# A change to a kernel

A Trainium2 kernel in raw Bass. Each change is traced through the code before it is run; then its result is given, and at the end why.

## The inputs

From the reference program:

~~~python
kernel_name = 'mk_dlrm_tower_d1_rec_r8_418a2e'
~~~

The reference program's inputs, by name, type and shape:

~~~text
dense_ctx: float32 [2048, 16]
ids: int32 [2048, 32]
tbl_0: float32 [1000, 16]
tbl_1: float32 [125000, 16]
tbl_2: float32 [12500, 16]
tbl_3: float32 [1000, 16]
tbl_4: float32 [1000, 16]
tbl_5: float32 [1250, 16]
tbl_6: float32 [125000, 16]
tbl_7: float32 [125000, 16]
tbl_8: float32 [12500, 16]
tbl_9: float32 [1000, 16]
tbl_10: float32 [125000, 16]
tbl_11: float32 [12500, 16]
tbl_12: float32 [1250, 16]
tbl_13: float32 [12500, 16]
tbl_14: float32 [1250, 16]
tbl_15: float32 [125000, 16]
tbl_16: float32 [1250, 16]
tbl_17: float32 [12500, 16]
tbl_18: float32 [1000, 16]
tbl_19: float32 [1250, 16]
tbl_20: float32 [1000, 16]
tbl_21: float32 [1000, 16]
tbl_22: float32 [12500, 16]
tbl_23: float32 [125000, 16]
tbl_24: float32 [12500, 16]
tbl_25: float32 [12500, 16]
tbl_26: float32 [125000, 16]
tbl_27: float32 [1000, 16]
tbl_28: float32 [12500, 16]
tbl_29: float32 [1250, 16]
tbl_30: float32 [1000, 16]
tbl_31: float32 [1250, 16]
W_top1: float32 [208, 512]
b_top1: float32 [512]
W_top2: float32 [512, 256]
b_top2: float32 [256]
W_top3: float32 [256, 1]
L0_rec_W0: float32 [32, 32, 64]
L0_rec_W1: float32 [32, 64, 64]
L0_rec_W2: float32 [32, 64, 64]
~~~

## The kernel

This version passes the check below. Lines that stand in the diff are not repeated here, as marked.

~~~python
from contextlib import ExitStack
import concourse.bass as bass
from concourse import mybir
import numpy as np
ALU = mybir.AluOpType
ACT = mybir.ActivationFunctionType
AX_X = mybir.AxisListType.X
F32 = mybir.dt.float32
I32 = mybir.dt.int32
P = 128
FIELDS = 32
DIM = 16
K = 64
BATCH = 2048
Q = P // FIELDS
SB = 64
STEPS = BATCH // SB
COLS = SB * DIM
BLK = COLS // 2
XI = COLS // Q // DIM
TILES = BATCH // P
C0 = 5
CP = C0 - 1
CL = FIELDS * K // P
NT = CL // 2
NA = CP
# ... lines 27 to 47 stand in the diff
    if layer == 1:
        return max(0, 2 * CD * s - CD)
    return min(2 * CD * (s + 1), 2 * CD * STEPS - CD)
def pool_from(s, layer):
    if layer == 1:
        return max(0, 2 * s - 1)
    return min(2 * s + 2, 2 * STEPS - 1)
def build_kernel(nc, ids, table, first_row, dense_t, w0_mh, w0_hm, w1, w2, w_top1, b_top1, w_top2,
                 b_top2, w_top3, scratch, y):
    with ExitStack() as ctx:
        def sb(name, shape, dt=F32):
            return ctx.enter_context(nc.sbuf_tensor(name, shape, dt))
        def psum(name, shape, dt=F32):
            return ctx.enter_context(nc.psum_tensor(name, shape, dt))
        def sem(name):
            return ctx.enter_context(nc.semaphore(name))
        ids_s = sb("ids_s", [P, STEPS * XI], I32)
        first_s = sb("first_s", [P, 1], I32)
        x_rows = sb("x_rows", [P, 2, XI * DIM])
        spread = sb("spread", [P, 3, NT, COLS])
        q_tile = sb("q_tile", [P, COLS])
        p_dve = sb("p_dve", [P, RING, COLS])
        p_pool = sb("p_pool", [P, COLS])
        x_s = sb("x_s", [P, 2, COLS])
        p_l0 = sb("p_l0", [P, C0, COLS])
        out_l = sb("out_l", [P, 3, BLK])
        z = sb("z", [P, 2, 3, 2, SB // 2])
        z_all = sb("z_all", [P, 2, P])
        h1 = sb("h1", [P, H1 // P, P])
        h2 = sb("h2", [P, H2 // P, P])
        y_row = sb("y_row", [1, P])
        w0_b = sb("w0_b", [P, CP, K])
        w0_s = sb("w0_s", [P, C0, K])
        w1_s = sb("w1_s", [P, CL, K])
        w2_s = sb("w2_s", [P, CL, K])
        wt1 = sb("wt1", [P, 2, H1])
        wt2 = sb("wt2", [P, H1 // P, H2])
        wt3 = sb("wt3", [P, H2 // P])
        bt1 = sb("bt1", [P, H1 // P])
        bt2 = sb("bt2", [P, H2 // P])
        acc0 = psum("acc0", [P, BLK])
        acc1 = [psum(f"acc1_{u}", [P, BLK]) for u in range(2)]
        acc2 = psum("acc2", [P, BLK])
        xa = psum("xa", [P, COLS])
        xb = psum("xb", [P, COLS])
        ids_loaded = sem("ids_loaded")
        ids_rest_loaded = sem("ids_rest_loaded")
        w_loaded = sem("w_loaded")
        ids_ready = sem("ids_ready")
        w0_ready = sem("w0_ready")
# ... lines 98 to 107 stand in the diff
        dve_used = sem("dve_used")
        pool_made = sem("pool_made")
        pool_used = sem("pool_used")
        x1s_ready = sem("x1s_ready")
        x2s_ready = sem("x2s_ready")
        x1a_ready = sem("x1a_ready")
        x1b_ready = sem("x1b_ready")
        x2a_ready = sem("x2a_ready")
        x2b_ready = sem("x2b_ready")
        out_ready = [sem(f"out{n}_ready") for n in range(3)]
        z_made = [sem(f"z{n}_made") for n in range(3)]
        z_moved = sem("z_moved")
        dense_loaded = sem("dense_loaded")
        mlp_made = sem("mlp_made")
        mlp_done = sem("mlp_done")
        y_stored = sem("y_stored")
        CONSTS = [
            (w0_s[:, 0:CP, :], w0_mh[0:CP * P].rearrange("(c p) k -> p c k", p=P)),
            (w0_b[:], w0_hm.rearrange("(c p) k -> p c k", p=P)),
            (w0_s[0:FIELDS, CP, :], w0_mh[CP * P:]),
            (w1_s[:], w1.rearrange("(c p) k -> p c k", p=P)),
            (w2_s[:], w2.rearrange("(c p) k -> p c k", p=P)),
            (wt2[:], w_top2.rearrange("(c p) n -> p c n", p=P)),
            (wt3[:], w_top3), (bt1[:], b_top1), (bt2[:], b_top2),
            (wt1[:, 0, :], w_top1[0:P]), (wt1[0:TOP, 1, :], w_top1[P:]),
        ]
# ... lines 134 to 171 stand in the diff
            sp.dma_start(ids_s[:, 0:FIRST_IDS], ids[:, 0:FIRST_IDS]).then_inc(ids_loaded, 16)
            sp.dma_start(first_s[:], first_row).then_inc(ids_loaded, 16)
# ... lines 174 to 194 stand in the diff
                s, i = divmod(n, XI)
                if n == 0:
                    pool.wait_ge(ids_ready, 1)
# ... lines 198 to 214 stand in the diff
                n = pool_from(s, layer)
                pool.wait_ge(x1s_ready if layer == 1 else x2s_ready, s + 1)
                if layer == 1:
                    pool.wait_ge(b_loaded[s % 3], 16 * Q * (s // 3 + 1))
                if n > 0:
                    pool.wait_ge(pool_used, n)
                nc.gpsimd.tensor_tensor(p_pool[:], spread[:, s % 3, POOL_CHUNK, :], x_s[:, layer - 1, :],
                                        ALU.mult).then_inc(pool_made, 1)
# ... lines 223 to 252 stand in the diff
                    for q in range(Q):
                        last = nc.scalar.activation(
                            xb[q * FIELDS:(q + 1) * FIELDS, b * BLK:(b + 1) * BLK],
                            hi if q % 2 == 0 else lo, ACT.Relu)
                last.then_inc(signal, 1)
            def relu_s(acc, layer, signal):
                for b in range(2):
                    for to in 0, K:
                        last = nc.scalar.activation(x_s[to:to + K, layer - 1, b * BLK:(b + 1) * BLK],
# ... lines 262 to 279 stand in the diff
                relu_s(acc0, 1, x1s_ready)
            def out_0(s):
                if s > 0:
                    act.wait_ge(z_made[0], s)
                nc.scalar.activation(out_l[:, 0, :], acc0[:], ACT.Relu).then_inc(out_ready[0], 1)
            def x1_b(s):
                if s == 1:
                    act.wait_ge(dve_made, CD)
                if s >= 2:
                    act.wait_ge(dve_made, dve_from(s - 2, 2) + CD)
# ... lines 290 to 295 stand in the diff
                    act.wait_ge(dve_made, dve_from(s - 1, 2) + POOL_CHUNK)
                relu_a(acc1[s % 2], x2a_ready)
            def x2_b(s):
                if s + 1 < STEPS:
                    act.wait_ge(dve_made, dve_from(s + 1, 1) + CD)
                else:
                    act.wait_ge(dve_made, dve_from(s - 1, 2) + CD)
                relu_b(acc1[s % 2], x2b_ready)
            def x2_s(s):
                if s > 0:
                    act.wait_ge(pool_made, pool_from(s - 1, 2) + 1)
                relu_s(acc1[s % 2], 2, x2s_ready)
            def out_1(s):
                if s > 0:
                    act.wait_ge(z_made[1], s)
                nc.scalar.activation(out_l[:, 1, :], acc1[s % 2][:], ACT.Relu).then_inc(out_ready[1], 1)
            def out_2(s):
                act.wait_ge(dve_used, dve_from(s, 2) + CD)
                if s > 0:
                    act.wait_ge(z_made[2], s)
                nc.scalar.activation(out_l[:, 2, :], acc2[:], ACT.Relu).then_inc(out_ready[2], 1)
            def move_sums(t, to, k, n):
                to_cols = z_all[to:to + K, k, :].rearrange("p (u b i) -> p b u i", u=2, b=2)
                for b in range(2):
                    last = nc.scalar.activation(to_cols[:, b], z[b * K:(b + 1) * K, t % 2, n], ACT.Copy)
                return last
            def move_z01(t):
                act.wait_ge(z_made[0], 2 * (t + 1))
                move_sums(t, 0, 0, 0)
                act.wait_ge(z_made[1], 2 * (t + 1))
                move_sums(t, K, 0, 1)
            def move_z2(t):
                act.wait_ge(z_made[2], 2 * (t + 1))
                move_sums(t, 0, 1, 2).then_inc(z_moved, 1)
            def load_dense(t):
                act.dma_start(z_all[K:TOP, 1, :], dense_t[:, t * P:(t + 1) * P]).then_inc(dense_loaded, 16)
            def mlp1(t):
                act.wait_ge(mlp_made, 3 * t + 1)
                for n in range(H1 // P):
                    last = nc.scalar.activation(h1[:, n, :], acc0[:, n * P:(n + 1) * P], ACT.Relu,
                                                bias=bt1[:, n:n + 1])
                last.then_inc(mlp_done, 1)
                if t + 1 < TILES:
                    load_dense(t + 1)
            def mlp2(t):
                act.wait_ge(mlp_made, 3 * t + 2)
                for n in range(H2 // P):
                    last = nc.scalar.activation(h2[:, n, :], acc0[:, n * P:(n + 1) * P], ACT.Relu,
                                                bias=bt2[:, n:n + 1])
                last.then_inc(mlp_done, 1)
            def mlp3(t):
                act.wait_ge(mlp_made, 3 * t + 3)
                if t > 0:
                    act.wait_ge(y_stored, 16 * t)
                nc.scalar.activation(y_row[:], acc0[0:1, 0:P], ACT.Copy).then_inc(mlp_done, 1)
# ... lines 351 to 358 stand in the diff
            for s in range(STEPS):
                t = s // 2 - 2
                even = s % 2 == 0
                x1_b(s)
                if s >= 2:
# ... lines 364 to 370 stand in the diff
                if t >= 0 and not even:
# ... lines 372 to 383 stand in the diff
                    x1_a(s + 1)
                    x1_s(s + 1)
# ... lines 386 to 393 stand in the diff
            mlp3(TILES - 2)
            move_z01(TILES - 1)
            out_2(STEPS - 1)
            move_z2(TILES - 1)
            mlp1(TILES - 1)
            mlp2(TILES - 1)
            mlp3(TILES - 1)
            act.wait_ge(y_stored, 16 * TILES)
        @block.vector
        def _(dve):
            def over(x, n):
                return x.rearrange("p (o n) -> p o n", o=1).broadcast_to([P, n, x.shape[1]])
            def products(s, layer, c, n):
                i = dve_from(s, layer) + dve_slot(c)
                if i + n > RING:
                    dve.wait_ge(dve_used, i + n - RING)
                to, tile = i % RING, c % NT
                x = xa if c < NT else xb
                nc.vector.tensor_tensor(p_dve[:, to:to + n, :], spread[:, s % 3, tile:tile + n, :],
                                        over(x[:], n), ALU.mult).then_inc(dve_made, n)
            def layer1(s, c, n):
                if c == 0:
                    dve.wait_ge(x1a_ready, s + 1)
                    dve.wait_ge(a_loaded[s % 3], 16 * Q * (s // 3 + 1))
                if c <= NA < c + n:
                    dve.wait_ge(b_loaded[s % 3], 16 * Q * (s // 3 + 1))
                if c == NT:
                    dve.wait_ge(x1b_ready, s + 1)
                products(s, 1, c, n)
            def layer2(s, c, n):
                if c == 0:
                    dve.wait_ge(x2a_ready, s + 1)
                if c == NT:
                    dve.wait_ge(x2b_ready, s + 1)
                products(s, 2, c, n)
            def sums(s, n):
                if s % 2 == 0 and s >= 4:
                    dve.wait_ge(z_moved, s // 2 - 1)
                dve.wait_ge(out_ready[n], s + 1)
# ... lines 433 to 448 stand in the diff
            dve.wait_ge(ids_rest_loaded, 16)
            nc.vector.tensor_tensor(ids_s[:, FIRST_IDS:], ids_s[:, FIRST_IDS:],
                                    first_s[:].broadcast_to([P, STEPS * XI - FIRST_IDS]),
                                    ALU.add).then_inc(ids_ready, 1)
            dve.wait_ge(w_loaded, LOADED)
            for part in (w0_s[:, 0:CP - 1, :], w0_b[:, 0:CP - 1, :]), \
# ... lines 455 to 476 stand in the diff
                if c == CL - 2:
                    sums(STEPS - 1, 1)
                layer2(STEPS - 1, c, n)
            sums(STEPS - 1, 2)
        @block.tensor
        def _(pe):
            def contract(acc, w, prod, start, stop):
                for b in range(2):
                    last = nc.tensor.matmul(acc[b * K:(b + 1) * K, :], w,
                                            prod[:, b * BLK:(b + 1) * BLK], start=start, stop=stop)
                return last
# ... lines 488 to 516 stand in the diff
                if c != POOL_CHUNK:
                    i = dve_from(s, 2) + dve_slot(c)
# ... lines 519 to 525 stand in the diff
            def mlp1(t):
                pe.wait_ge(z_moved, t + 1)
                pe.wait_ge(dense_loaded, 16 * (t + 1))
                pe.wait_ge(x1b_ready, min(2 * t + 5, STEPS))
                pe.wait_ge(out_ready[0], min(2 * t + 5, STEPS))
                if t > 0:
                    pe.wait_ge(mlp_done, 3 * t)
                for n in range(H1 // P):
                    cols = slice(n * P, (n + 1) * P)
                    nc.tensor.matmul(acc0[:, cols], wt1[:, 0, cols], z_all[:, 0, :],
                                     start=True, stop=False)
                    last = nc.tensor.matmul(acc0[:, cols], wt1[0:TOP, 1, cols], z_all[0:TOP, 1, :],
                                            start=False, stop=True)
                last.then_inc(mlp_made, 1)
            def mlp2(t):
                pe.wait_ge(mlp_done, 3 * t + 1)
                pe.wait_ge(x1b_ready, min(2 * t + 6, STEPS))
                pe.wait_ge(out_ready[0], min(2 * t + 6, STEPS))
                for n in range(H2 // P):
                    cols = slice(n * P, (n + 1) * P)
                    for k in range(H1 // P):
                        last = nc.tensor.matmul(acc0[:, cols], wt2[:, k, cols], h1[:, k, :],
                                                start=(k == 0), stop=(k == H1 // P - 1))
                last.then_inc(mlp_made, 1)
            def mlp3(t):
                pe.wait_ge(mlp_done, 3 * t + 2)
                for k in range(H2 // P):
                    last = nc.tensor.matmul(acc0[0:1, 0:P], wt3[:, k:k + 1], h2[:, k, :],
                                            start=(k == 0), stop=(k == H2 // P - 1))
# ... lines 555 to 561 stand in the diff
                for c in range(CL):
                    layer1(s, c)
                    if t >= 0 and even and c == MLP1_AFTER:
                        mlp1(t)
                    if t >= 0 and not even and c == MLP2_AFTER:
# ... lines 567 to 574 stand in the diff
                        if c == (L0_AFTER if s > 1 else L0_OF_2_AFTER) and s + 1 < STEPS:
                            layer0(s + 1, 3 * t + (1 if even else 3))
                        if s + 1 == STEPS and c == LATE_MLP1_AFTER:
                            mlp1(TILES - 2)
                        if s + 1 == STEPS and c == LATE_MLP2_AFTER:
                            mlp2(TILES - 2)
            for c in range(CL):
# ... lines 582 to 589 stand in the diff
    m = np.concatenate([m, np.arange(FIELDS)])
    return m, (m + np.concatenate([delta + 1, np.zeros(FIELDS, int)])) % FIELDS
def layer_rows():
    c, p = np.divmod(np.arange(CL * P), P)
    m = (p % FIELDS + Q * (c % NT) + p // FIELDS + 1) % FIELDS
    h = (p + FIELDS * (c // NT)) % K
    return m * K + h
def kernel(**inputs):
    import concourse.bacc as bacc
    from concourse.bass_utils import run_bass_kernel_spmd
    raw = {k: np.asarray(v) for k, v in inputs.items()}
    m, h = pairs()
# ... lines 602 to 609 stand in the diff
        w2=raw["L0_rec_W2"].reshape(FIELDS * K, K)[layer_rows()],
        w_top1=raw["W_top1"], b_top1=raw["b_top1"].reshape(H1 // P, P).T,
        w_top2=raw["W_top2"], b_top2=raw["b_top2"].reshape(H2 // P, P).T,
        w_top3=raw["W_top3"].reshape(H2 // P, P).T,
    )
    arrays = {f"in_{k}": np.ascontiguousarray(v) for k, v in arrays.items()}
    nc = bacc.Bacc("TRN2", target_bir_lowering=False, num_devices=1)
    aps = {k[3:]: nc.dram_tensor(k, v.shape, mybir.dt.from_np(v.dtype), kind="ExternalInput").ap()
           for k, v in arrays.items()}
    y = nc.dram_tensor("y", (1, BATCH), F32, kind="ExternalOutput").ap()
    scratch = nc.dram_tensor("x0_of_steps", (STEPS, 2 * FIELDS, COLS), F32, kind="Internal").ap()
    build_kernel(nc, scratch=scratch, y=y, **aps)
    result = run_bass_kernel_spmd(nc, [arrays], core_ids=[0])
    return result.results[0]["y"].reshape(BATCH, 1)
~~~

## The check

Each version is built for the chip and then run in the instruction-level simulator with its race detector on. The run must end, and the outputs must be finite and agree with the reference within bounds. A version can fail by a data race, a semaphore race, a deadlock, NaN or inf, wrong values, a read of memory that it has not written, or a refusal by the build. The simulator fills memory that was never written with NaN and refuses most reads of bytes that still belong to an earlier tile. The race detector takes semaphore waits and drains, with what follows from them, as order. Queue order serves between TensorE's matmuls and transposes, except in the row-tile case below; on another engine it does not order a compute instruction's write after an earlier compute instruction's read, whatever the distance. It also counts as data races, when nothing orders them, two engines on one PSUM bank and 32-partition quadrant, reads included; two matmuls from different row tiles of one tiling mode into one bank and quadrant; and two Pool instructions in which different Q7 cores both read or both write the same 16 partitions, the cores being counted from each operand's start partition. A wait on an engine's compute instruction covers its earlier compute instructions. Most reads of SBUF or PSUM bytes last written under another tensor's name are refused, padding included.

## Change 1, to the kernel above

~~~diff
--- before.py
+++ after.py
@@ -27,21 +27,32 @@
 POOL_CHUNK = NT - 1
 CD = CL - 1
 RING = 10
+SP_QUADS, ACT_QUADS = (0, 1), (2, 3)
 H1, H2 = 512, 256
 DENSE = 16
 TOP = K + DENSE
 GROUPS_L1 = [(0, 3), (3, 2), (5, 2), (8, 3), (11, 3), (14, 2)]
 GROUPS_L2 = [(0, 2), (2, 3), (5, 2), (8, 3), (11, 1), (12, 2), (14, 2)]
+GROUPS_LAST = [(0, 2), (2, 3), (5, 2), (8, 3), (11, 1), (12, 2), (14, 1), (15, 1)]
 A_USED = CD - (NT - NA)
 POOL_AFTER_L1, POOL_AFTER_L2 = 9, 11
+POOL_AFTER_L1_OF_0, POOL_AFTER_L2_OF_0 = 5, 14
 L0_AFTER = 3
-L0_OF_1_AFTER = 13
-L0_OF_2_AFTER = 9
+L0_OF_1_AFTER = 10, 13
+L0_OF_2_AFTER = 7
 GATHERED_BEFORE, THEN = 44, 4
 MLP1_AFTER, MLP2_AFTER, MLP3_AFTER = 5, 5, 13
-LATE_MLP1_AFTER, LATE_MLP2_AFTER, LATE_MLP3_AFTER = 10, 14, 3
+BUSY_BEFORE, BUSY_BETWEEN, BUSY_BEHIND = 4, 9, 6
+BUSY_AT_END = 4, 2, 1
+LATE_MLP1_AFTER, LATE_MLP2_AFTER, LATE_MLP3_AFTER = 6, 12, 1
 def gathers_before(s):
     return min(GATHERED_BEFORE + XI * s, XI * STEPS)
+def stored(s):
+    return 32 * (s + 3)
+def l0_by_dve(s):
+    return min(2 * CP * (s + 1), 5 * CP)
+def l0_by_pool(s):
+    return CP * (s - 1) - CP // 2
 def dve_slot(c):
     return c if c < POOL_CHUNK else c - 1
 def dve_from(s, layer):
@@ -98,10 +109,13 @@
         gathered = [sem(f"gathered{u}") for u in range(2)]
         x_stored = sem("x_stored")
         q_loaded = sem("q_loaded")
-        half_a_loaded = [sem(f"half_a{s}_loaded") for s in range(2)]
+        half_gathered = [[sem(f"half{b}_of_step{s}_gathered") for b in range(2)] for s in range(2)]
+        half_q_loaded = [[sem(f"half{b}_of_step{s}_q_loaded") for b in range(2)] for s in range(2)]
+        half_a_loaded = [[sem(f"half{b}_of_step{s}_a_loaded") for b in range(2)] for s in range(2)]
         a_loaded = [sem(f"a_loaded{u}") for u in range(3)]
         b_loaded = [sem(f"b_loaded{u}") for u in range(3)]
         l0_made = sem("l0_made")
+        l0_made_by_dve = sem("l0_made_by_dve")
         squares_made = sem("squares_made")
         l0_used = sem("l0_used")
         dve_made = sem("dve_made")
@@ -134,38 +148,60 @@
         LOADED = 16 * len(CONSTS)
         FIRST_IDS = 2 * XI
         block = ctx.enter_context(nc.Block())
+        def load_tiles_by(engine, s, first_tile, n, quads, signal):
+            for q in quads:
+                o = Q * first_tile + q + 1
+                first = scratch[s, o:o + 1, :]
+                src = bass.AP(first.tensor, first.offset, [[COLS, FIELDS], [Q * COLS, n], [1, COLS]])
+                engine.dma_start(spread[q * FIELDS:(q + 1) * FIELDS, s % 3, first_tile:first_tile + n, :],
+                                 src).then_inc(signal, 16)
+        def load_half_by(engine, s, b, quads):
+            cols = slice(b * BLK, (b + 1) * BLK)
+            for q in quads:
+                engine.dma_start(q_tile[q * FIELDS:(q + 1) * FIELDS, cols],
+                                 scratch[s, 0:FIELDS, cols]).then_inc(half_q_loaded[s][b], 16)
+            for i, n, signal in ((0, NA, half_a_loaded[s][0]),) if b == 0 else \
+                    ((0, NA // 2, half_a_loaded[s][1]), (NA // 2, NA - NA // 2, a_loaded[s])):
+                for q in quads:
+                    o = Q * i + q + 1
+                    first = scratch[s, o:o + 1, cols]
+                    src = bass.AP(first.tensor, first.offset, [[COLS, FIELDS], [Q * COLS, n], [1, BLK]])
+                    engine.dma_start(spread[q * FIELDS:(q + 1) * FIELDS, s, i:i + n, cols],
+                                     src).then_inc(signal, 16)
         @block.sync
         def _(sp):
+            def store_half(s, b):
+                sp.wait_ge(half_gathered[s][b], 16 * XI // 2)
+                n = XI // 2 * DIM
+                for first in 0, FIELDS:
+                    dst = scratch[s, first:first + FIELDS, b * BLK:(b + 1) * BLK].rearrange(
+                        "m (j n) -> m j n", j=Q)
+                    sp.dma_start(dst, x_rows[:, s, b * n:(b + 1) * n]).then_inc(x_stored, 16)
             def store_x(s):
-                sp.wait_ge(gathered[s % 2], 16 * XI * (s // 2 + 1))
+                sp.wait_ge(gathered[s % 2], 16 * XI * (s // 2))
                 for first in 0, FIELDS:
                     dst = scratch[s, first:first + FIELDS, :].rearrange("m (j n) -> (m j) n", j=Q)
                     sp.dma_start(dst, x_rows[:, s % 2, :]).then_inc(x_stored, 16)
-            def load_tiles(s, first_tile, n, signal):
-                for q in range(Q):
-                    o = Q * first_tile + q + 1
-                    first = scratch[s, o:o + 1, :]
-                    src = bass.AP(first.tensor, first.offset, [[COLS, FIELDS], [Q * COLS, n], [1, COLS]])
-                    sp.dma_start(spread[q * FIELDS:(q + 1) * FIELDS, s % 3, first_tile:first_tile + n, :],
-                                 src).then_inc(signal, 16)
+            def load_half(s, b, quads):
+                load_half_by(sp, s, b, quads)
             def load_a(s):
                 if s >= 3:
                     sp.wait_ge(dve_made, dve_from(s - 3, 2) + A_USED)
-                sp.wait_ge(x_stored, 32 * (s + 1))
-                if s < 2:
-                    load_tiles(s, 0, NA // 2, half_a_loaded[s])
-                    load_tiles(s, NA // 2, NA - NA // 2, a_loaded[s])
-                else:
-                    load_tiles(s, 0, NA, a_loaded[s % 3])
-            def load_b(s):
+                sp.wait_ge(x_stored, stored(s))
+                load_tiles_by(sp, s, 0, NA, range(Q), a_loaded[s % 3])
+            def load_b(s, quads):
                 if s >= 3:
                     sp.wait_ge(dve_made, dve_from(s - 3, 2) + CD)
                     sp.wait_ge(pool_made, pool_from(s - 3, 2) + 1)
-                load_tiles(s, NA, NT - NA, b_loaded[s % 3])
+                load_tiles_by(sp, s, NA, NT - NA, quads, b_loaded[s % 3])
+            def q_is_free(s):
+                if s >= 1:
+                    sp.wait_ge(l0_made_by_dve, l0_by_dve(s - 1))
+                    sp.wait_ge(squares_made, 2 * s)
+                if s >= 3:
+                    sp.wait_ge(l0_made, l0_by_pool(s - 1))
             def load_q(s):
-                if s >= 1:
-                    sp.wait_ge(l0_made, CP * s)
-                    sp.wait_ge(squares_made, s)
+                q_is_free(s)
                 for q in range(Q):
                     sp.dma_start(q_tile[q * FIELDS:(q + 1) * FIELDS, :],
                                  scratch[s, 0:FIELDS, :]).then_inc(q_loaded, 16)
@@ -174,21 +210,29 @@
             sp.dma_start(ids_s[:, FIRST_IDS:], ids[:, FIRST_IDS:]).then_inc(ids_rest_loaded, 16)
             for dst, src in CONSTS:
                 sp.dma_start(dst, src).then_inc(w_loaded, 16)
-            store_x(0)
-            sp.wait_ge(x_stored, 32)
-            load_q(0)
-            load_a(0)
-            load_b(0)
-            store_x(1)
-            sp.wait_ge(x_stored, 64)
-            load_q(1)
-            load_a(1)
-            for s in range(STEPS - 1):
-                load_b(s + 1)
-                if s + 2 < STEPS:
-                    store_x(s + 2)
-                    load_a(s + 2)
-                    load_q(s + 2)
+            for b in range(2):
+                store_half(0, b)
+                sp.wait_ge(x_stored, 32 * (b + 1))
+                load_half(0, b, SP_QUADS)
+            load_b(0, SP_QUADS)
+            store_half(1, 0)
+            sp.wait_ge(x_stored, 96)
+            q_is_free(1)
+            load_half(1, 0, range(Q))
+            store_half(1, 1)
+            sp.wait_ge(x_stored, 128)
+            load_half(1, 1, SP_QUADS)
+            load_b(1, SP_QUADS)
+            store_x(2)
+            sp.wait_ge(x_stored, stored(2))
+            load_q(2)
+            load_a(2)
+            for s in range(2, STEPS):
+                load_b(s, range(Q))
+                if s + 1 < STEPS:
+                    store_x(s + 1)
+                    load_a(s + 1)
+                    load_q(s + 1)
         @block.gpsimd
         def _(pool):
             def gather(n):
@@ -198,17 +242,17 @@
                 if n == FIRST_IDS:
                     pool.wait_ge(ids_ready, 2)
                 if i == 0 and s >= 2:
-                    pool.wait_ge(x_stored, 32 * (s - 1))
+                    pool.wait_ge(x_stored, stored(s - 2) if s >= 4 else 64 * (s - 1))
                 nc.gpsimd.indirect_dma_start(
                     out=x_rows[:, s % 2, i * DIM:(i + 1) * DIM], out_offset=None, in_=table,
                     in_offset=bass.IndirectOffsetOnAxis(ap=ids_s[:, n:n + 1], axis=0),
-                ).then_inc(gathered[s % 2], 16)
+                ).then_inc(half_gathered[s][i * 2 // XI] if s < 2 else gathered[s % 2], 16)
             def first_layer_products(s):
-                pool.wait_ge(q_loaded, 16 * Q * (s + 1))
+                pool.wait_ge(q_loaded, 16 * Q * (s - 1))
                 pool.wait_ge(a_loaded[s % 3], 16 * Q * (s // 3 + 1))
-                pool.wait_ge(l0_used, C0 * s)
+                pool.wait_ge(l0_used, 2 * s)
                 q = q_tile[:].rearrange("p (o n) -> p o n", o=1).broadcast_to([P, 2, COLS])
-                for c in 0, 2:
+                for c in (0, 2) if s > 2 else (2,):
                     nc.gpsimd.tensor_tensor(p_l0[:, c:c + 2, :], spread[:, s % 3, c:c + 2, :],
                                             q, ALU.mult).then_inc(l0_made, 2)
             def product(s, layer):
@@ -223,30 +267,31 @@
             def gathers(first, end):
                 for n in range(min(first, XI * STEPS), min(end, XI * STEPS)):
                     gather(n)
-            gathers(0, 2 * XI)
+            gathers(0, 3 * XI)
             product(0, 1)
-            gathers(2 * XI, 3 * XI)
             product(1, 1)
             gathers(3 * XI, gathers_before(1))
             for s in range(1, STEPS):
                 n = gathers_before(s)
                 if s + 1 < STEPS:
                     first_layer_products(s + 1)
-                gathers(n, n + THEN)
+                if s > 1:
+                    gathers(n, n + THEN)
                 product(s - 1, 2)
-                gathers(n + THEN, n + 2 * THEN)
+                gathers(n + THEN if s > 1 else n, n + 2 * THEN if s > 1 else n + THEN)
                 if s + 1 < STEPS:
                     product(s + 1, 1)
-                gathers(n + 2 * THEN, n + XI)
+                gathers(n + 2 * THEN if s > 1 else n + THEN, n + XI)
             product(STEPS - 1, 2)
         @block.scalar
         def _(act):
-            def relu_a(acc, signal):
-                for b in range(2):
+            def relu_a(acc, signal, halves=range(2)):
+                for b in halves:
                     for to in 0, K:
                         last = nc.scalar.activation(xa[to:to + K, b * BLK:(b + 1) * BLK],
                                                     acc[b * K:(b + 1) * K, :], ACT.Relu)
-                last.then_inc(signal, 1)
+                if halves[-1] == 1:
+                    last.then_inc(signal, 1)
             def relu_b(acc, signal):
                 for b in range(2):
                     lo, hi = acc[b * K:b * K + FIELDS, :], acc[b * K + FIELDS:(b + 1) * K, :]
@@ -262,18 +307,29 @@
                                                     acc[b * K:(b + 1) * K, :], ACT.Relu)
                 last.then_inc(signal, 1)
             def squares(s):
-                act.wait_ge(q_loaded, 16 * Q * (s + 1))
+                act.wait_ge(q_loaded, 16 * Q * (s - 1))
+                act.wait_ge(l0_used, 2 * s)
+                nc.scalar.activation(p_l0[0:FIELDS, CP, :], q_tile[0:FIELDS, :],
+                                     ACT.Square).then_inc(squares_made, 2)
+            def half_squares(s, b):
+                act.wait_ge(half_q_loaded[s][b], 16 * Q)
                 if s > 0:
-                    act.wait_ge(l0_used, C0 * s)
-                nc.scalar.activation(p_l0[0:FIELDS, CP, :], q_tile[0:FIELDS, :],
+                    act.wait_ge(l0_used, 2 * s)
+                cols = slice(b * BLK, (b + 1) * BLK)
+                nc.scalar.activation(p_l0[0:FIELDS, CP, cols], q_tile[0:FIELDS, cols],
                                      ACT.Square).then_inc(squares_made, 1)
             def x1_a(s):
-                act.wait_ge(l0_used, C0 * (s + 1))
                 if s == 1:
                     act.wait_ge(dve_made, POOL_CHUNK)
                 if s >= 2:
                     act.wait_ge(dve_made, dve_from(s - 2, 2) + POOL_CHUNK)
-                relu_a(acc0, x1a_ready)
+                if s < 2:
+                    for b in range(2):
+                        act.wait_ge(l0_used, 2 * s + b + 1)
+                        relu_a(acc0, x1a_ready, [b])
+                else:
+                    act.wait_ge(l0_used, 2 * (s + 1))
+                    relu_a(acc0, x1a_ready)
             def x1_s(s):
                 if s > 0:
                     act.wait_ge(pool_made, pool_from(s - 1, 1) + 1)
@@ -290,6 +346,8 @@
                 relu_b(acc0, x1b_ready)
             def x2_a(s):
                 act.wait_ge(dve_used, dve_from(s, 1) + CD)
+                if s == 0:
+                    act.wait_ge(pool_used, 1)
                 if s + 1 < STEPS:
                     act.wait_ge(dve_made, dve_from(s + 1, 1) + POOL_CHUNK)
                 else:
@@ -351,8 +409,13 @@
                 act.wait_ge(mlp_done, 3 * t + 3)
                 act.dma_start(y[:, t * P:(t + 1) * P], y_row[:]).then_inc(y_stored, 16)
             load_dense(0)
+            for b in range(2):
+                act.wait_ge(x_stored, 32 * (b + 1))
+                load_half_by(act, 0, b, ACT_QUADS)
+                if b == 1:
+                    load_tiles_by(act, 0, NA, NT - NA, ACT_QUADS, b_loaded[0])
+                half_squares(0, b)
             act.wait_ge(w_loaded, LOADED)
-            squares(0)
             x1_a(0)
             x1_s(0)
             out_0(0)
@@ -364,7 +427,13 @@
                     out_2(s - 2)
                 if s >= 1:
                     x2_a(s - 1)
-                if s + 1 < STEPS:
+                if s == 0:
+                    half_squares(1, 0)
+                    act.wait_ge(x_stored, 128)
+                    load_half_by(act, 1, 1, ACT_QUADS)
+                    load_tiles_by(act, 1, NA, NT - NA, ACT_QUADS, b_loaded[1])
+                    half_squares(1, 1)
+                if s > 1 and s + 1 < STEPS:
                     squares(s + 1)
                 if t >= 0 and even:
                     mlp1(t)
@@ -372,12 +441,17 @@
                     mlp2(t)
                 if s >= 1:
                     x2_b(s - 1)
+                if s == STEPS - 1:
+                    move_z01(TILES - 2)
+                    move_z2(TILES - 2)
+                if s == 1:
+                    squares(2)
                 if t >= 0 and not even:
                     mlp3(t)
                 if s >= 1:
                     x2_s(s - 1)
                     out_1(s - 1)
-                if s % 2 == 1 and s >= 3:
+                if s % 2 == 1 and 3 <= s < STEPS - 1:
                     move_z01(s // 2 - 1)
                     move_z2(s // 2 - 1)
                 if s + 1 < STEPS:
@@ -386,8 +460,8 @@
                     out_0(s + 1)
             x2_a(STEPS - 1)
             mlp1(TILES - 2)
+            mlp2(TILES - 2)
             x2_b(STEPS - 1)
-            mlp2(TILES - 2)
             out_2(STEPS - 2)
             x2_s(STEPS - 1)
             out_1(STEPS - 1)
@@ -433,16 +507,26 @@
                 nc.vector.reduce_sum(z[:, s // 2 % 2, n, s % 2, :],
                                      out_l[:, n, :].rearrange("p (i d) -> p i d", d=DIM),
                                      AX_X).then_inc(z_made[n], 1)
-            def first_layer_products(s):
-                dve.wait_ge(q_loaded, 16 * Q * (s + 1))
-                dve.wait_ge(half_a_loaded[s], 16 * Q)
+            def first_layer_half(s, b, first, n):
+                dve.wait_ge(half_q_loaded[s][b], 16 * Q)
+                if b == 0:
+                    dve.wait_ge(half_a_loaded[s][0], 16 * Q)
+                elif first == 0:
+                    dve.wait_ge(half_a_loaded[s][1], 16 * Q)
+                else:
+                    dve.wait_ge(a_loaded[s], 16 * Q)
                 if s > 0:
-                    dve.wait_ge(l0_used, C0 * s)
-                for c in 0, 2:
-                    if c == 2:
-                        dve.wait_ge(a_loaded[s], 16 * Q)
-                    nc.vector.tensor_tensor(p_l0[:, c:c + 2, :], spread[:, s % 3, c:c + 2, :],
-                                            over(q_tile[:], 2), ALU.mult).then_inc(l0_made, 2)
+                    dve.wait_ge(l0_used, 2 * s)
+                cols = slice(b * BLK, (b + 1) * BLK)
+                nc.vector.tensor_tensor(p_l0[:, first:first + n, cols], spread[:, s, first:first + n, cols],
+                                        over(q_tile[:, cols], n), ALU.mult).then_inc(l0_made_by_dve, n)
+            def first_layer_of_2():
+                dve.wait_ge(q_loaded, 16 * Q)
+                dve.wait_ge(a_loaded[2], 16 * Q)
+                dve.wait_ge(l0_used, 4)
+                n = CP // 2
+                nc.vector.tensor_tensor(p_l0[:, 0:n, :], spread[:, 2, 0:n, :],
+                                        over(q_tile[:], n), ALU.mult).then_inc(l0_made_by_dve, 2 * n)
             dve.wait_ge(ids_loaded, 32)
             nc.vector.tensor_tensor(ids_s[:, 0:FIRST_IDS], ids_s[:, 0:FIRST_IDS],
                                     first_s[:].broadcast_to([P, FIRST_IDS]), ALU.add).then_inc(ids_ready, 1)
@@ -455,22 +539,29 @@
                     (w0_s[0:K, CP - 1, :], w0_b[0:K, CP - 1, :]), \
                     (w0_s[K:P - FIELDS, CP - 1, :], w0_b[K:P - FIELDS, CP - 1, :]):
                 nc.vector.tensor_tensor(part[0], part[0], part[1], ALU.add).then_inc(w0_ready, 1)
-            first_layer_products(0)
+            first_layer_half(0, 0, 0, CP)
+            first_layer_half(0, 1, 0, CP // 2)
+            first_layer_half(0, 1, CP // 2, CP // 2)
             for s in range(STEPS):
                 for c, n in GROUPS_L1:
                     if c == NT:
                         sums(s, 0)
                         if s >= 2:
                             sums(s - 2, 1)
-                    if s == 0 and c == L0_OF_1_AFTER + 1:
-                        first_layer_products(1)
+                    if s == 0 and c == L0_OF_1_AFTER[0] + 1:
+                        first_layer_half(1, 0, 0, CP)
+                    if s == 0 and c == L0_OF_1_AFTER[1] + 1:
+                        first_layer_half(1, 1, 0, CP // 2)
+                        first_layer_half(1, 1, CP // 2, CP // 2)
                     layer1(s, c, n)
                 if s >= 2:
                     sums(s - 2, 2)
                 if s >= 1:
                     for c, n in GROUPS_L2:
+                        if s == 1 and c == L0_OF_2_AFTER + 1:
+                            first_layer_of_2()
                         layer2(s - 1, c, n)
-            for c, n in GROUPS_L2:
+            for c, n in GROUPS_LAST:
                 if c == NT:
                     sums(STEPS - 2, 1)
                     sums(STEPS - 2, 2)
@@ -488,29 +579,52 @@
             def layer0(s, mlp_evictions):
                 if mlp_evictions > 0:
                     pe.wait_ge(mlp_done, mlp_evictions)
-                for c in range(C0):
+                pe.wait_ge(x1b_ready, s)
+                pe.wait_ge(out_ready[0], s)
+                for c in CP, *range(CP):
                     rows = P if c < CP else FIELDS
-                    if c == 0 and s > 0:
-                        pe.wait_ge(x1b_ready, s)
-                        pe.wait_ge(out_ready[0], s)
-                    if c < CP:
-                        pe.wait_ge(l0_made, CP * s + c + 1)
+                    if c == CP:
+                        pe.wait_ge(squares_made, 2 * (s + 1))
+                    elif s == 2 and c < CP // 2:
+                        pe.wait_ge(l0_made_by_dve, l0_by_dve(2))
                     else:
-                        pe.wait_ge(squares_made, s + 1)
-                    contract(acc0, w0_s[0:rows, c, :], p_l0[0:rows, c, :], c == 0, c == C0 - 1
-                             ).then_inc(l0_used, 1)
+                        pe.wait_ge(l0_made, l0_by_pool(s) - CP + c + 1)
+                    last = contract(acc0, w0_s[0:rows, c, :], p_l0[0:rows, c, :], c == CP, c == CP - 1)
+                last.then_inc(l0_used, 2)
+            def layer0_half(s, b):
+                if s > 0 and b == 0:
+                    pe.wait_ge(x1b_ready, s)
+                    pe.wait_ge(out_ready[0], s)
+                for c in CP, *range(CP):
+                    rows = P if c < CP else FIELDS
+                    if c == CP:
+                        pe.wait_ge(squares_made, 2 * s + b + 1)
+                    else:
+                        pe.wait_ge(l0_made_by_dve, 2 * CP * s + CP * b + c + 1)
+                    last = nc.tensor.matmul(acc0[b * K:(b + 1) * K, :], w0_s[0:rows, c, :],
+                                            p_l0[0:rows, c, b * BLK:(b + 1) * BLK],
+                                            start=c == CP, stop=c == CP - 1)
+                last.then_inc(l0_used, 1)
+            def keep_busy(acc, n):
+                for _ in range(n):
+                    nc.tensor.matmul(acc[0:K, :], w1_s[:, 0, :],
+                                     wt2[:, 0:BLK // H2, :].rearrange("p k n -> p (k n)"), start=True, stop=True)
+            def pool_chunk(s, stop):
+                pe.wait_ge(pool_made, pool_from(s, 1) + 1)
+                contract(acc1[s % 2], w1_s[:, POOL_CHUNK, :], p_pool[:], False, stop
+                         ).then_inc(pool_used, 1)
             def layer1(s, c):
                 if c == 0 and s >= 2:
                     pe.wait_ge(out_ready[1], s - 1)
                 if c != POOL_CHUNK:
                     i = dve_from(s, 1) + dve_slot(c)
                     pe.wait_ge(dve_made, i + 1)
-                    contract(acc1[s % 2], w1_s[:, c, :], p_dve[:, i % RING, :], c == 0, c == CL - 1
-                             ).then_inc(dve_used, 1)
-                if c == POOL_AFTER_L1:
-                    pe.wait_ge(pool_made, pool_from(s, 1) + 1)
-                    contract(acc1[s % 2], w1_s[:, POOL_CHUNK, :], p_pool[:], False, False
-                             ).then_inc(pool_used, 1)
+                    contract(acc1[s % 2], w1_s[:, c, :], p_dve[:, i % RING, :], c == 0,
+                             c == CL - 1 and s > 0).then_inc(dve_used, 1)
+                if s == 1 and c == POOL_AFTER_L1_OF_0:
+                    pool_chunk(0, True)
+                if s > 0 and c == POOL_AFTER_L1:
+                    pool_chunk(s, False)
             def layer2(s, c):
                 if c == 0 and s > 0:
                     pe.wait_ge(out_ready[2], s)
@@ -519,7 +633,7 @@
                     pe.wait_ge(dve_made, i + 1)
                     contract(acc2, w2_s[:, c, :], p_dve[:, i % RING, :], c == 0, c == CL - 1
                              ).then_inc(dve_used, 1)
-                if c == POOL_AFTER_L2:
+                if c == (POOL_AFTER_L2 if s > 0 else POOL_AFTER_L2_OF_0):
                     pe.wait_ge(pool_made, pool_from(s, 2) + 1)
                     contract(acc2, w2_s[:, POOL_CHUNK, :], p_pool[:], False, False
                              ).then_inc(pool_used, 1)
@@ -555,7 +669,11 @@
                 last.then_inc(mlp_made, 1)
             pe.wait_ge(w_loaded, LOADED)
             pe.wait_ge(w0_ready, 3)
-            layer0(0, 0)
+            keep_busy(acc2, BUSY_BEFORE)
+            layer0_half(0, 0)
+            keep_busy(acc2, BUSY_BETWEEN)
+            layer0_half(0, 1)
+            keep_busy(acc2, BUSY_BEHIND)
             for s in range(STEPS):
                 t = s // 2 - 2
                 even = s % 2 == 0
@@ -567,8 +685,8 @@
                         mlp2(t)
                     if t >= 0 and not even and c == MLP3_AFTER:
                         mlp3(t)
-                    if s == 0 and c == L0_OF_1_AFTER:
-                        layer0(1, 0)
+                    if s == 0 and c in L0_OF_1_AFTER:
+                        layer0_half(1, L0_OF_1_AFTER.index(c))
                 if s > 0:
                     for c in range(CL):
                         layer2(s - 1, c)
@@ -582,8 +700,12 @@
                 layer2(STEPS - 1, c)
                 if c == LATE_MLP3_AFTER:
                     mlp3(TILES - 2)
+            pe.wait_ge(out_ready[1], STEPS)
+            keep_busy(acc1[0], BUSY_AT_END[0])
             mlp1(TILES - 1)
+            keep_busy(acc1[0], BUSY_AT_END[1])
             mlp2(TILES - 1)
+            keep_busy(acc1[0], BUSY_AT_END[2])
             mlp3(TILES - 1)
 def pairs():
     delta, m = np.divmod(np.arange(CP * P), FIELDS)
@@ -602,8 +724,10 @@
     w0 = raw["L0_rec_W0"]
     tables = [raw[f"tbl_{f}"] for f in range(FIELDS)]
     starts = np.cumsum([0] + [len(t) for t in tables[:-1]]).astype(np.int32)
+    ids = raw["ids"].reshape(STEPS, Q, XI, FIELDS).transpose(3, 1, 0, 2).reshape(P, STEPS, XI)
+    ids_of_halves = raw["ids"][:2 * SB].reshape(2, 2, Q, XI // 2, FIELDS).transpose(4, 2, 0, 1, 3)
     arrays = dict(
-        ids=raw["ids"].reshape(STEPS, Q, XI, FIELDS).transpose(3, 1, 0, 2).reshape(P, STEPS * XI),
+        ids=np.concatenate([ids_of_halves.reshape(P, 2, XI), ids[:, 2:]], axis=1).reshape(P, STEPS * XI),
         table=np.concatenate(tables), first_row=np.repeat(starts, Q)[:, None],
         dense_t=raw["dense_ctx"].T, w0_mh=w0[m, h], w0_hm=w0[h, m][:CP * P],
         w1=raw["L0_rec_W1"].reshape(FIELDS * K, K)[layer_rows()],
~~~

### Trace

1. Hunks in order.
 - Constants: quads, GROUPS_LAST, slots for layer 0, busy counts; `stored`, `l0_by_dve`, `l0_by_pool`.
 - Semaphores: half_gathered, half_q_loaded, half_a_loaded per step and half, l0_made_by_dve.
 - Helpers/SP: steps 0 and 1 stored and loaded by halves (q_tile, spread, scratch); ACT takes quads 2, 3 of some.
 - Pool: 48 gathers first; new thresholds; step 2 makes only p_l0 chunks 2, 3.
 - ACT: half squares, half relu_a, pool_used wait, moved squares(2), late moves, mlp2.
 - DVE: half products, step 2's chunks 0, 1, GROUPS_LAST.
 - PE: layer0 starts with chunk 4; halves; keep_busy on acc2 and acc1[0]; pool chunk of step 0 deferred.
 - Host: ids of steps 0, 1 reordered.

2. Sizes: XI=16, COLS=1024, BLK=512, NT=8, NA=CP=4, CL=16, CD=15, STEPS=32, TILES=16.
Host order `transpose(4, 2, 0, 1, 3)` gives (field, j, step, half, i). `store_half` writes row m, column b*512+j*128+i*16, that is example 32b+8j+i: natural order, as for full steps. The destination is [32,4,128] and the source [128,128], equal in elements and in order. No printed line shows whether the builder demands equal shapes, and the Trainium skill does not say; this stays a build risk.

3. x_stored: each half adds 32, so steps 0, 1 end at 64, 128 and step 2 at 160 = stored(2). SP waits 32, 64, 96, 128, 160 before each next store, so ACT's waits of 32, 64, 128 cannot be met by other stores. Pool: step 2 waits 64, step 3 waits 128, step 4 waits stored(2)=160. half_gathered receives 8*16=128 = `16 * XI // 2`; gathered[0] for step 2 receives 256 = `16 * XI * (s // 2)`. Store of half 1 and load of half 0 touch disjoint columns of scratch.

4. Loads. half_q_loaded[0][b]: two SP quads plus two ACT quads, 64. half_a[0][0] has four tiles, half 0; half_a[0][1] tiles 0-1 and a_loaded[0] tiles 2-3, half 1; each 64. For step 1, SP loads half 0 in all quads; half 1 is split. b_loaded[0] and [1] also reach 64. Source rows reach 3+1+31+12=47 for A and 63 for B: inside 64.
Can ACT overwrite q_tile half 1 while DVE still reads it for step 0? ACT first passes half_squares(1,0), whose half_q_loaded DMA SP issued after `q_is_free(1)`: l0_made_by_dve 8, squares_made 2. Ordered.

5. Counts of layer 0. DVE: 4, then 2 and 2, giving 8 after step 0, 16 after step 1, then `2 * n`=4 giving 20 = l0_by_dve(2). PE half waits 8s+4b+c+1 run to 16. Pool: 2 after step 2, 6 after step 3; PE at step 2, c=2,3 waits 1, 2; at step 3 waits 3..6. squares_made: 2, 4, 6. l0_used: one per half, two per later step; guards `2 * s` agree. q_is_free(3) asks 20, 6 and 2, thus covers all three readers of step 2.

6. PSUM. Half 0 of acc0 is partitions 0-63, half 1 64-127. ACT reads half 0 at l0_used 1 while PE writes half 1: the same bank, different quadrants, which the Trainium skill's PSUM page says is no collision and separate zero regions. ACT writes xa bank 0, guarded by dve_made 7 at step 1. The start flag sits on chunk CP, 32 rows and 64 columns, the same output as the following 128-row matmuls, so the bits cover it. Does the 32-row matmul beside 128-row ones cross row tiles of one mode? The sizes differ, so the modes differ; the old order had the same neighbour at its other end.
keep_busy reads w1_s and wt2 (w_loaded waited), [128,64] against contiguous [128,512], into acc2 before layer2(0) starts there anew.

7. Start-up hang? ACT: half squares of 0, x1_a(0), out_0(0), x1_b(0), half_squares(1,0), wait 128, half_squares(1,1), x1_a(1). 128 needs gathers below 32 and DVE's step 0 products, none of which needs ACT's later work. PE at s=0 runs half(1,0) after c=10; DVE makes it before group (11,3). Half (1,1) after c=13 is made before (14,2). DVE ring: i=10,n=3 waits 3; i=13,n=2 waits 5, both already consumed. This start-up proceeds.

8. Deferred pool chunk. PE consumes p_pool of (0,1) at s=1, c=5 with stop True; the c=15 matmul now has stop False. `act.wait_ge(pool_used, 1)` in x2_a(0) keeps ACT off acc1[0]; x2_b, x2_s, out_1 follow on ACT. product(1,1) waits pool_used 1, then PE uses it at c=9; product(0,2) waits 2 and is consumed at c=14; product(2,1) waits 3. The order 0,1,2,3 matches pool_from. x2_a(0) needs dve_made 22, seven chunks of L1(1), needing only xa: reachable.

9. Step 2. DVE runs first_layer_of_2 before (8,3) of layer2(0); PE calls layer0(2) after c=7. SP's load_q(2) needs l0_made_by_dve 16, squares 4, and gathers below 48, all issued before product(0,1). squares(2) follows x2_b(0), which needs dve_made 30. Pool's first_layer_products(2) waits q_loaded 64, a_loaded[2] 64, l0_used 4. x1_a(2) then waits l0_used 6 and dve_made 37, the latter reached before first_layer_of_2. Gathers 60-63 follow product(0,2), so store_x(3) proceeds; load_a(3) waits 30+11=41, which covers tiles 0-3 of slot 0. No cycle.

10. Middle trip, s=10: squares(11) waits q_loaded 640 and l0_used 22; PE's layer0(11) waits squares 24, l0_made 38, Pool's total after step 11. q_is_free(12) waits the same 38 and 24.

11. Tail. At s=31 ACT moves tile 14 after x2_b(30). z_made[2]=30 needs sums(29,2), right after L1(31) on DVE, using out_2(29), already issued; x2_b(30) needs only L1(31). z_all's old readers ended before ACT passed mlp1(13) at s=30. PE mlp1(14) after c=6 needs z_moved 15 and mlp_done 42, from mlp3(13). ACT mlp2(14) needs PE c=12 of layer2(30), whose pool chunk at c=11 needs x2s_ready 31, issued at s=31. mlp3(14) at c=1 of layer2(31) needs mlp_done 44, now before x2_b(31); layer2(31) c=0 needs out_2(30), which waits dve_used 945. DVE's 950,n=2 needs 942. sums(30,1) and sums(30,2) have producers ahead; GROUPS_LAST still has c=14 for sums(31,1), and totals 15 products. The chain ends.
The final keep_busy on acc1[0] follows out_ready[1] 32; ACT's readers of step 30 precede it.

12. Weighing: no certain fault. The riskiest new access is ACT's read of acc1[0] in x2_a(0) with the group left open by layer1(0); `act.wait_ge(pool_used, 1)` closes it. The residual doubt is the unequal shapes in store_half at the build, then a hang in a left-out line. The forecast is that the version will pass.

Verdict before the run: it passes the check (chance of passing: 80 in 100).

### Result

The version passed the check.

## Why change 1 passed

A near version failed with a data race:

~~~text
RaceCondition: Single-core race (core 0)
READ(x0_of_steps) without proper synchronization with prior op WRITE(x0_of_steps) that updates x_stored to 144, but this READ only waited on x_stored >= 128. Both are SDMA packets (numbered per (queue, engine) ring, over the whole run, in the order their producers registered them): prior is packets on HWDGE queue of SP (qSPDynamicHW) engines 0,1,2,3,4,5,6,7,8,9,10,11,12,13,14,15 (#50 on engine 0); current is packets on HWDGE queue of SP (qSPDynamicHW) engines 0,1,2,3,4,5,6,7,8,9,10,11,12,13,14,15 (#52 on engine 0): the two DMAs spray these bytes over their engines differently (or the simulator [cut]
[cut]
~~~

From that version to this one:

~~~diff
--- before.py
+++ after.py
@@ -49,5 +49,5 @@
     return min(GATHERED_BEFORE + XI * s, XI * STEPS)
 def stored(s):
-    return 32 * (s + 2)
+    return 32 * (s + 3)
 def l0_by_dve(s):
     return min(2 * CP * (s + 1), 5 * CP)
~~~

The easiest place to break was the store count. Steps 0 and 1 are now stored by halves. Each half issues two DMAs of 16, so each step adds 64 to `x_stored`, where a later step adds 32. The total is 128 after step 1 and 160 after step 2, which is `stored(2)` with `return 32 * (s + 3)`.

With `32 * (s + 2)`, `sp.wait_ge(x_stored, stored(2))` asks only 128, which the four halves already give. SP then issues `load_q(2)` while the stores of `store_x(2)` may still be in flight. The message fits: the prior write takes `x_stored` to 144, the first of step 2's two stores, and the read waited on 128. The pair is likely that store (rows 0 to 31 of `scratch[2]`) and a `load_q(2)` read of the same rows; the message does not name the step.

The deciding rule comes from the Trainium skill's DMA page, and the message agrees: a DMA's read is not ordered after an earlier DMA's write, even on one queue, so here the reader must wait for the writer's full semaphore count. The Pool guard `stored(s - 2) if s >= 4` takes the same constant: step 4 waits 160, so the store of step 2 has read `x_rows` before it is gathered over. The near version held that guard at 128 too, but the printed message does not report it.

On a chip. No chip run of this version is shown, and a pass in the simulator leaves that open.

The trace in hindsight. Step 3 decided it: it counted 32 per half, 64 and 128 after steps 0 and 1, and 160 = `stored(2)`, then checked the Pool's waits of 64, 128 and 160. That is the count the near version breaks, though step 12 named the read of `acc1[0]` in `x2_a(0)` as the riskiest access. The result settles step 2's doubt: the build took the [32,4,128] destination with the [128,128] source. It also settles step 12's doubt about a hang in left-out lines, for the simulator. Steps 8, 9 and 11 use `dve_from` or `pool_from`, whose return lines are printed.

To carry over. When some steps of a loop start to increment a shared DMA semaphore more often than the rest, recount every threshold on it from the running total, since a DMA that reads DRAM is not ordered after the DMA that wrote it merely by the same queue.
